# Four early panels instead of three: new group order, shared score rows, a re-homed accumulation buffer, and a re-spaced plan for the final stage

A Trainium2 kernel in raw Bass, reviewed for correctness before it was run.

## The reference

~~~python
import numpy as np
import jax
import jax.numpy as jnp
def _softmax(x, axis=-1):
    return jax.nn.softmax(x, axis=axis)
def _gelu(x):
    return jax.nn.gelu(x, approximate=True)
def _silu(x):
    return jax.nn.silu(x)
def _sigmoid(x):
    return jax.nn.sigmoid(x)
def _layernorm(x, axis=-1, eps=1e-5):
    m = jnp.mean(x, axis=axis, keepdims=True)
    v = jnp.var(x, axis=axis, keepdims=True)
    return (x - m) / jnp.sqrt(v + eps)
def _scatter_add(tgt, idx, src, axis=0):
    return tgt.at[idx].add(src)
def _segment_sum(src, seg, n):
    return jax.ops.segment_sum(src, seg, n)
kernel_name = 'mk_adj_resnorm_d2_adj_128_c4228a'
def setup_inputs(seed: int = 0):
    np.random.seed(seed)
    _w = jnp.asarray
    def _rec_inputs():
        import jax
        import jax.numpy as jnp
        _gk = jax.random.key(seed)
        x = -0.000929 + 1 * jax.random.normal(jax.random.fold_in(_gk, 1), (8192, 128), jnp.float32)
        _w = (1.0 + jnp.arange(8192, dtype=jnp.float32)) ** -0.5
        _w = _w / _w.mean()
        _pij = jnp.clip(0.000976562 * _w[:, None] * _w[None, :], 0.0, 1.0)
        _a = jax.random.uniform(jax.random.fold_in(_gk, 2), (8192, 8192)) < _pij
        _a = jnp.logical_or(_a, jnp.eye(8192, dtype=bool))
        _af = _a.astype(jnp.float32)
        _af = _af * jax.random.uniform(jax.random.fold_in(_gk, 3), (8192, 8192), jnp.float32, 0.05, 1)
        adj = _af
        return x, adj
    x, adj = _rec_inputs()
    def _L0_gnn_setup():
        import jax, jax.numpy as jnp
        import numpy as np
        N = 8192
        H = 128
        key = jax.random.key(seed)
        k_x, k_A, k_W = jax.random.split(key, 3)
        x = jax.random.normal(k_x, (N, H), dtype=jnp.float32)
        A = jax.random.uniform(k_A, (N, N), dtype=jnp.float32)
        alpha = jnp.array([0.5], dtype=jnp.float32)
        bound = 1.0 / np.sqrt(H)
        W = jax.random.uniform(k_W, (H, H), dtype=jnp.float32, minval=-bound, maxval=bound)
        b = jnp.zeros((H,), dtype=jnp.float32)
        t = jnp.zeros((1,), dtype=jnp.float32)
        return {'t': t, 'x': x, 'A': A, 'alpha': alpha, 'W': W, 'b': b}
    _L0_gnn_all = _L0_gnn_setup()
    _L0_gnn_in = {k: v for k, v in _L0_gnn_all.items() if k in ('t', 'alpha', 'W', 'b', )}
    del _L0_gnn_all
    def _L1_gnn_setup():
        import jax, jax.numpy as jnp
        import numpy as np
        MIN_NORM = 1e-15
        PROJ_EPS = 1e-05
        C = 1.0
        def artanh(x):
            x = jnp.clip(x, -1.0 + 1e-07, 1.0 - 1e-07)
            return 0.5 * (jnp.log1p(x) - jnp.log1p(-x))
        def logmap0(p, c):
            sqrt_c = c ** 0.5
            norm = jnp.maximum(jnp.linalg.norm(p, axis=-1, keepdims=True), MIN_NORM)
            return p * (artanh(sqrt_c * norm) / (sqrt_c * norm))
        def expmap0(u, c):
            sqrt_c = c ** 0.5
            norm = jnp.maximum(jnp.linalg.norm(u, axis=-1, keepdims=True), MIN_NORM)
            return jnp.tanh(sqrt_c * norm) * u / (sqrt_c * norm)
        def proj(x, c):
            norm = jnp.maximum(jnp.linalg.norm(x, axis=-1, keepdims=True), MIN_NORM)
            maxnorm = (1.0 - PROJ_EPS) / c ** 0.5
            return jnp.where(norm > maxnorm, x / norm * maxnorm, x)
        def dense_att(x, adj, w, b):
            d = x.shape[-1]
            s_left = x @ w[:d]
            s_right = x @ w[d:]
            score = jax.nn.sigmoid(s_left[:, None] + s_right[None, :] + b[0])
            return adj * score
        key = jax.random.key(seed)
        k1, k2, k3, k4 = jax.random.split(key, 4)
        n, d = (8192, 128)
        x = jax.random.normal(k1, (n, d), jnp.float32) * 0.01
        adj = (jax.random.uniform(k2, (n, n), jnp.float32) < 0.005).astype(jnp.float32)
        std = 1.0 / np.sqrt(2 * d)
        w_par = jax.random.normal(k3, (2 * d,), jnp.float32) * std
        w_chi = jax.random.normal(k4, (2 * d,), jnp.float32) * std
        b_par = jnp.zeros((1,), jnp.float32)
        b_chi = jnp.zeros((1,), jnp.float32)
        return {'x': x, 'adj': adj, 'w_par': w_par, 'b_par': b_par, 'w_chi': w_chi, 'b_chi': b_chi}
    _L1_gnn_all = _L1_gnn_setup()
    _L1_gnn_in = {k: v for k, v in _L1_gnn_all.items() if k in ('w_par', 'b_par', 'w_chi', 'b_chi', )}
    del _L1_gnn_all
    return {
        "x": x,
        "adj": adj,
        "L0_gnn_t": _L0_gnn_in["t"],
        "L0_gnn_alpha": _L0_gnn_in["alpha"],
        "L0_gnn_W": _L0_gnn_in["W"],
        "L0_gnn_b": _L0_gnn_in["b"],
        "L1_gnn_w_par": _L1_gnn_in["w_par"],
        "L1_gnn_b_par": _L1_gnn_in["b_par"],
        "L1_gnn_w_chi": _L1_gnn_in["w_chi"],
        "L1_gnn_b_chi": _L1_gnn_in["b_chi"],
    }
def reference(x, adj, L0_gnn_t, L0_gnn_alpha, L0_gnn_W, L0_gnn_b, L1_gnn_w_par, L1_gnn_b_par, L1_gnn_w_chi, L1_gnn_b_chi):
    import jax
    import jax.numpy as jnp
    def _L0_gnn_ref(t, x, A, alpha, W, b):
        import jax, jax.numpy as jnp
        import numpy as np
        N = 8192
        H = 128
        a = alpha[0]
        A_prime = a * A
        diag = jnp.diagonal(A_prime) + (1.0 - a)
        A_prime = A_prime.at[jnp.arange(N), jnp.arange(N)].set(diag)
        out_degree = A_prime.sum(axis=1)
        inv_deg = jnp.where(out_degree == 0.0, 0.0, 1.0 / out_degree)
        x = inv_deg[:, None] * A_prime @ x
        x = x @ W.T + b
        return jax.nn.relu(x)
    def _L1_gnn_ref(x, adj, w_par, b_par, w_chi, b_chi):
        import jax, jax.numpy as jnp
        import numpy as np
        MIN_NORM = 1e-15
        PROJ_EPS = 1e-05
        C = 1.0
        def artanh(x):
            x = jnp.clip(x, -1.0 + 1e-07, 1.0 - 1e-07)
            return 0.5 * (jnp.log1p(x) - jnp.log1p(-x))
        def logmap0(p, c):
            sqrt_c = c ** 0.5
            norm = jnp.maximum(jnp.linalg.norm(p, axis=-1, keepdims=True), MIN_NORM)
            return p * (artanh(sqrt_c * norm) / (sqrt_c * norm))
        def expmap0(u, c):
            sqrt_c = c ** 0.5
            norm = jnp.maximum(jnp.linalg.norm(u, axis=-1, keepdims=True), MIN_NORM)
            return jnp.tanh(sqrt_c * norm) * u / (sqrt_c * norm)
        def proj(x, c):
            norm = jnp.maximum(jnp.linalg.norm(x, axis=-1, keepdims=True), MIN_NORM)
            maxnorm = (1.0 - PROJ_EPS) / c ** 0.5
            return jnp.where(norm > maxnorm, x / norm * maxnorm, x)
        def dense_att(x, adj, w, b):
            d = x.shape[-1]
            s_left = x @ w[:d]
            s_right = x @ w[d:]
            score = jax.nn.sigmoid(s_left[:, None] + s_right[None, :] + b[0])
            return adj * score
        x_tangent = logmap0(x, C)
        adj_att_par = dense_att(x_tangent, adj, w_par, b_par)
        adj_att_chi = dense_att(x_tangent, adj.T, w_chi, b_chi)
        support_t = adj_att_chi @ x_tangent + adj_att_par @ x_tangent
        return proj(expmap0(support_t, C), C)
    x = _layernorm(x + _L0_gnn_ref(L0_gnn_t, x, adj, L0_gnn_alpha, L0_gnn_W, L0_gnn_b), axis=-1)
    x = _layernorm(x + _L1_gnn_ref(x, adj, L1_gnn_w_par, L1_gnn_b_par, L1_gnn_w_chi, L1_gnn_b_chi), axis=-1)
    return x
_drawn_inputs = setup_inputs
def setup_inputs(seed=0):
    import zlib
    import numpy as np
    out = dict(_drawn_inputs(seed))
    spreads = {'L0_gnn_b': (0.0, 0.1)}
    factors = {'L1_gnn_w_par': 3.801, 'L1_gnn_w_chi': 4.306}
    for name, (base, spread) in spreads.items():
        noise = np.random.default_rng([zlib.crc32(name.encode()), seed]).standard_normal(out[name].shape)
        drawn = base * np.exp(spread * noise) if base else spread * noise
        out[name] = jnp.asarray(drawn.astype(out[name].dtype))
    for name, factor in factors.items():
        out[name] = (out[name] * factor).astype(out[name].dtype)
    return out
~~~

## The kernel before

This version passed the check below.

Parts that the change does not touch are left out, as marked.

~~~python
from contextlib import ExitStack
import concourse.bass as bass
from concourse import mybir
F32 = mybir.dt.float32
ALU = mybir.AluOpType
ACT = mybir.ActivationFunctionType
N = 8192
P = 128
D = 128
BP = 1024
NPAN = N // BP
TPP = BP // P
BANK = 512
GC = 512
GT = GC // P
NG = N // GC
TURNED = 0
LN_EPS = 1e-5
MIN_NORM = 1e-15
CLIP = 1.0 - 1e-7
MAXNORM = 1.0 - 1e-5
CH = 2 * BP
UPP = N // P
PPP = UPP // 2
PAIRS = NPAN * PPP
EARLY = 3
RING = 7
EXTRA = 3
CB = 3
KB = 3
SB = 3
PE_LAG = 2
(T_EVAC, T_FOLD, T_DEG, T_INV, T_LIN, T_RES, T_STATS, T_STD, T_RSTD, T_X1, T_SQ, T_NRM, T_LOGA, T_LN, T_FAC, T_XT,
 T_TURN, T_XTT, T_PRP, T_PRCR, T_ROWS, T_COPY, T_LOADL) = (0, 0, 1, 2, 4, 6, 7, 8, 9, 10, 11, 12, 13, 14, 15, 16,
                                                           18, 18, 19, 20, 22, 23, 25)
T_LOADX, T_SCALEX = 25, 29
T_UNITS = 22
T_OWN = 27
LATE_PE = {2: T_DEG, 6: T_LIN, 27: T_TURN, 31: T_PRP, 34: T_ROWS}
LATE_ACT = {14: T_STD, 17: T_X1, 19: T_SQ, 21: T_NRM, 24: T_LN, 27: T_XT, 32: T_XTT, 39: T_COPY}
LATE_DVE = {5: T_INV, 10: T_RES, 11: T_STATS, 14: T_RSTD, 21: T_LOGA, 24: T_FAC, 34: T_PRCR}
def early_groups():
    groups = []
    for a in range(NPAN - 1):
        for p in range(min(EARLY, a + 1)):
            groups.append((p, range(0 if p == a else a * TPP, (a + 1) * TPP), a))
    return groups
def plan():
    unit_at, units, ends, waiting = {}, [], [], []
    groups = early_groups()
    for k, (p, tiles, a) in enumerate(groups):
        for jt in tiles:
            waiting.append((k, p, jt, (a + 1) * PPP + (T_OWN if p == a else T_UNITS)))
    for g in range(PAIRS):
        if waiting and waiting[0][3] <= g:
            k, p, jt, _ = waiting.pop(0)
            unit_at[g] = len(units)
            units.append((k, p, jt))
    n_early = len(units)
    units += [(k, p, jt) for k, p, jt, _ in waiting]
    order = []
    for k in range(EARLY, NPAN):
        order.append((k, range(UPP)))
        if k - EARLY < EARLY:
            order.append((k - EARLY, range((NPAN - 1) * TPP, UPP)))
    for p, tiles in order:
        if len(tiles) == UPP:
            own = range(p * TPP, (p + 1) * TPP)
            rest = [jt for jt in tiles if jt not in own]
            tiles = rest + list(own) if p < NPAN - 1 else rest[:24] + list(own) + rest[24:]
        groups.append((p, tiles, NPAN - 1))
        units += [(len(groups) - 1, p, jt) for jt in tiles]
    for n, (k, _, _) in enumerate(units):
        if n + 1 == len(units) or units[n + 1][0] != k:
            ends.append(n)
    return unit_at, units, n_early, groups, ends
UNIT_AT, UNIT, N_EARLY, GROUPS, ENDS = plan()
UNITS = len(UNIT)
GROUP_START = {0: 0} | {ENDS[k - 1] + 1: k for k in range(1, len(ENDS))}
LATE0 = N_EARLY
TURN = 4
BLOCK = [n for n in range(N_EARLY, UNITS) if UNIT[n][1] >= EARLY and UNIT[n][2] // TPP == UNIT[n][1]]
OWN = [n for i, n in enumerate(BLOCK) if i % TPP < TURN]
OWN_AT = {n: i for i, n in enumerate(OWN)}
BLOCK_AT = {n: i // TPP for i, n in enumerate(BLOCK)}
def is_first(n):
    return n in GROUP_START
def is_end(n):
    return ENDS[UNIT[n][0]] == n
def finals():
    out, base = [], {}
    for k, (p, tiles, a) in enumerate(GROUPS):
        if a == NPAN - 1:
            base[p] = ENDS[k] + 1
    for p in range(EARLY, NPAN):
        out.append((p, base[p]))
        if p - EARLY < EARLY:
            out.append((p - EARLY, base[p] + 34))
    return out
FINALS = finals()
FIN_OF = {p: k for k, (p, _) in enumerate(FINALS)}
F_EVAC, F_SQUARE, F_NORMS, F_NORMS_SLOT, F_ROOT, F_FLOOR, F_INV, F_RSTD, F_SHIFT, F_TANH, F_MAPPED, F_INV2, F_SCALES, \
    F_NORM, F_TURN, F_SLOT, F_ADD, F_STATS, F_AGGR = 3, 4, 4, 6, 7, 8, 9, 9, 11, 12, 13, 14, 16, 14, 16, 18, 19, 20, 28
F_EPS = 30
F_STORE = 36
L_ROOT, L_RSTD, L_SHIFT, L_NORM = 34, 36, 37, 40
F_STEPS = 9
def f_steps(k, i):
    return k * F_STEPS + i
SLOT_TWO, SLOT_THREE = LATE0, LATE0 + 41
def slot_plan():
    plans = {"unit": {}, "norms": {}, "final": {}}
    holder = {0: ("layer 0", 0), 1: ("passage", 0), 2: None}
    starts = {b + F_NORMS_SLOT: ("norms", k) for k, (_, b) in enumerate(FINALS)}
    starts |= {b + F_SLOT: ("final", k) for k, (_, b) in enumerate(FINALS)}
    uses = []
    for n in range(UNITS):
        if n in starts:
            uses.append(starts[n] + (n,))
        uses.append(("unit", n, n))
    uses += [("norms", len(FINALS) - 1, UNITS), ("final", len(FINALS) - 1, UNITS)]
    last = 2
    for kind, i, n in uses:
        if n < SLOT_TWO:
            s = 2
        elif n < SLOT_THREE:
            s = 0 if last == 2 else 2
        else:
            s = (last + 1) % SB
        last = s
        plans[kind][i] = (s, holder[s])
        holder[s] = (kind, i)
    return plans["unit"], plans["norms"], plans["final"]
SLOT_OF_UNIT, SLOT_OF_NORMS, SLOT_OF_FINAL = slot_plan()
ROWS_GONE = max(k for k, (p, _, a) in enumerate(GROUPS) if p == 2 and a < NPAN - 1)
def load_plan():
    kinds = []
    for g in range(PAIRS):
        kinds.append(("pair", g))
        if g in UNIT_AT and UNIT_AT[g] % 2 == 0:
            kinds += [("nat", UNIT_AT[g] // 2), ("trn", UNIT_AT[g] // 2)]
    late = len(kinds)
    for c in range((N_EARLY + 1) // 2, UNITS // 2):
        if 2 * c not in BLOCK_AT:
            kinds += [("nat", c), ("trn", c)]
        elif 2 * c - 2 not in BLOCK_AT:
            kinds += [("nat", c + i) for i in range(TPP // 2)]
            kinds += [("trn", c + i) for i in range(TURN // 2, TPP // 2)]
    entries, held, count, out = list(range(RING)), {}, {}, []
    for i, (kind, j) in enumerate(kinds):
        if i == late + RING - 1:
            entries = list(range(RING, RING + EXTRA)) + entries
        if kind == "nat" and 2 * j == (ENDS[ROWS_GONE] + 16) // 2 * 2:
            entries.insert(0, RING + EXTRA)
        e = entries.pop(0)
        entries.append(e)
        count[e] = count.get(e, 0) + 1
        out.append((kind, j, e, held.get(e), count[e]))
        held[e] = (kind, j)
    return out
LOADS = load_plan()
LOAD_OF = {(kind, j): (e, c) for kind, j, e, _, c in LOADS}
def row_plan():
    out, use, end_of = {}, [0, 0, 0], [None, None, None]
    buf = 0
    for k, (p, tiles, a) in enumerate(GROUPS):
        if a < NPAN - 1:
            b = p
            if (p, "early") not in out:
                use[b] += 1
                out[(p, "early")] = (b, use[b], None)
        else:
            b = buf % 2
            buf += 1
            use[b] += 1
            out[k] = (b, use[b], end_of[b])
        end_of[b] = ENDS[k]
    return out
ROWS_OF = row_plan()
def rows_of(n):
    k, p, _ = UNIT[n]
    return ROWS_OF[(p, "early")] if GROUPS[k][2] < NPAN - 1 else ROWS_OF[k]
def evac_plan():
    pair_of = {n: g for g, n in UNIT_AT.items()}
    at_pair, at_unit = {}, {}
    for k, (p, _, a) in enumerate(GROUPS):
        if a == NPAN - 1:
            continue
        e = ENDS[k]
        if e in pair_of and pair_of[e] + 3 < PAIRS:
            at_pair[pair_of[e] + 3] = k
        elif e < N_EARLY:
            at_unit[N_EARLY + 1] = k
        else:
            at_unit[e + 4] = k
    return at_pair, at_unit
EVAC_AT_PAIR, EVAC_AT_UNIT = evac_plan()
ADDED = [sum(p < EARLY and p < a < NPAN - 1 for p, _, a in GROUPS[:k]) for k in range(len(GROUPS))]
ADDED_ALL = ADDED[-1]
ROW_LOAD_AT = {}
for _k, (_p, _t, _a) in enumerate(GROUPS):
    if _a == NPAN - 1:
        ROW_LOAD_AT.setdefault(ROWS_OF[_k][2] + 2, []).append(_k)
MORE = LATE0 + 16
def buffer_of(n, few):
    if n < MORE:
        return n % few, n - few if n >= few else None
    k = (n - MORE) % (few + 1)
    return (few, n - few - 1 if n > MORE else None) if k == 0 else ((MORE + k - 1) % few, n - few - 1)
APART = {n for n in range(MORE + 8, UNITS) if n % 8 == 2 and n not in OWN_AT}
SUMS = [n + 1 - sum(m in APART for m in range(n + 1)) for n in range(UNITS)]
LAST_OF_EARLY = {ENDS[k]: k for k, (p, _, a) in enumerate(GROUPS) if p < EARLY and a == NPAN - 1}
GROUP_OF_FINAL = [max(k for k, (q, _, _) in enumerate(GROUPS) if q == p) for p, _ in FINALS]
def adj_resnorm_kernel(nc, x_g, xT, g_blk, a_blk, WT, b_row, alpha, w_par, b_par, w_chi, b_chi, out):
    with ExitStack() as ctx:
        def sb(name, shape):
            return ctx.enter_context(nc.sbuf_tensor(name, shape, F32))
        def sem(name):
            return ctx.enter_context(nc.semaphore(name))
        ring = sb("ring", [P, RING * CH])
        xA = sb("xA", [P, N])
        xtA = sb("xtA", [P, N])
        acc = sb("acc", [P, EARLY * BP])
        scores = sb("scores", [P, 3, 2, BP])
        chi_few = sb("chi", [P, CB, BP])
        keys_few = sb("keys", [P, KB, BP])
        dsum = sb("dsum", [P, 2 * BP])
        yb = sb("yb", [P, BP])
        taken = sb("taken", [P, BP])
        res = sb("res", [P, BP])
        xTt = yb
        rows = xTt[0:TPP, 0:2 * P]
        prcr = sb("prcr", [P, UPP * 2])
        ones = sb("ones", [P, 1])
        ident = sb("ident", [P, P])
        WTs = sb("WTs", [P, D])
        w4 = sb("w4", [P, 4])
        scored = sb("scored", [P, 2 * TPP])
        bpc = sb("bpc", [P, 2])
        bpc2 = sb("bpc2", [P, 2 * TPP])
        bb = sb("bb", [P, D])
        alph = sb("alph", [P, 1])
        oma = sb("oma", [P, 1])
        epsc = sb("epsc", [P, 1])
        mv = sb("mv", [P, TPP, 2])
        bst = sb("bst", [P, TPP, 6])
        small = sb("small", [P, 20, TPP])
        (std, rstd, ss, nrm, nrm2, clp, om, rom, tt2, uu, lnu, um1, zz, ums, l1p,
         dg, sf, rc, inv, mb) = [small[:, k, :] for k in range(20)]
        fs = sb("fs", [P, 12, UPP])
        mvf = sb("mvf", [P, UPP, 2])
        bstf = sb("bstf", [P, TPP, 6])
        s_n, s_nm, s_th, s_rn, s_s1, s_n2, s_s, s_sd, s_rs, s_mb, s_fac, s_e = [fs[:, k, :] for k in range(12)]
        uT = dsum[:, 0:BP]
        sqT = dsum[:, BP:2 * BP]
        x1f = [yb, res]
        def entry(e):
            if e == RING + EXTRA:
                return scores[:, 2, :, :].rearrange("p k c -> p (k c)")
            return ring[:, e * CH:(e + 1) * CH] if e < RING else xA[:, (e - RING) * CH:(e - RING + 1) * CH]
        def chi(n):
            b, _ = buffer_of(n, CB)
            return chi_few[:, b, :] if b < CB else xA[:, EXTRA * CH:EXTRA * CH + BP]
        def keys(n):
            return keys_few[:, n % KB, :]
        own_par = [taken[:, :], xA[:, EXTRA * CH + BP:EXTRA * CH + 2 * BP]]
        def natural_of_own(n, k):
            return loaded("nat", (BLOCK[BLOCK_AT[n] * TPP] + k) // 2), k % 2
        def loaded(kind, j):
            e, c = LOAD_OF[(kind, j)]
            return entry(e), r_in[e], 16 * c
        def columns(t, k):
            at = k // 2 * 2 * P + k % 2
            return t[:, at:at + 2 * P - 1:2]
        def half(t, n):
            return t[:, (n % 2) * BP:(n % 2 + 1) * BP]
        ps = [ctx.enter_context(nc.psum_tensor(f"ps{k}", [P, CH], F32)) for k in range(2)]
        slots = [ps[0][:, 0:BP], ps[0][:, BP:CH], ps[1][:, 0:BP]]
        Y, E = slots[0], slots[1]
        outp = ps[1][:, BP:CH]
        plcl_d = nc.dram_tensor("plcl_d", [2, N], F32)
        const_in = sem("const_in")
        ident_ready = sem("ident_ready")
        oma_ready = sem("oma_ready")
        bpc2_ready = sem("bpc2_ready")
        x_in = [sem(f"x_in{G}") for G in range(NG)]
        r_in = [sem(f"r_in{e}") for e in range(RING + EXTRA + 1)]
        l_in = [sem(f"l_in{k}") for k in range(3)]
        l0_used = sem("l0_used")
        deg_added = sem("deg_added")
        folded = sem("folded")
        deg_ready = sem("deg_ready")
        dve_step = sem("dve_step")
        inv_ready = sem("inv_ready")
        xT_in = sem("xT_in")
        xTs_scaled = sem("xTs_scaled")
        y_evac = sem("y_evac")
        h_ready = sem("h_ready")
        res_ready = sem("res_ready")
        var_ready = sem("var_ready")
        std_ready = sem("std_ready")
# ... lines 302 to 316 left out
        rows_out = sem("rows_out")
        c_ready = sem("c_ready")
        p_ready = sem("p_ready")
        own_turned = sem("own_turned")
        m1_ready = sem("m1_ready")
        m2_ready = sem("m2_ready")
        k_ready = sem("k_ready")
        kt_used = sem("kt_used")
        out_evac = sem("out_evac")
        acc_added = sem("acc_added")
        uT_ready = sem("uT_ready")
        norms_ready = sem("norms_ready")
# ... lines 329 to 344 left out
        N_CONST = 9
        def slot_free(eng, before):
            kind, i = before
            if kind == "unit" and i in APART:
                eng.wait_ge(m1_ready, i + 1)
            elif kind == "unit":
                eng.wait_ge(k_ready, SUMS[i])
            elif kind == "norms":
                eng.wait_ge(f_norm, i + 1)
            elif kind == "final":
                eng.wait_ge(v_ready, i + 1)
            elif kind == "layer 0":
                eng.wait_ge(y_evac, NPAN)
            else:
                eng.wait_ge(rows_ready, NPAN)
                eng.wait_ge(prcr_ready, NPAN)
        block = ctx.enter_context(nc.Block())
        @block.sync
        def _(sp):
            def wait_free(e, before):
                if before is None:
                    if e == RING + EXTRA:
                        sp.wait_ge(c_ready, ENDS[ROWS_GONE] + 1)
                        sp.wait_ge(p_ready, ENDS[ROWS_GONE] + 1)
                    elif e >= RING:
                        sp.wait_ge(l0_used, PAIRS)
                    return
                kind, j = before
                if kind == "pair":
                    sp.wait_ge(l0_used, j + 1)
                    sp.wait_ge(deg_added, j + 1)
                elif kind == "trn":
                    sp.wait_ge(m1_ready, 2 * j + 2)
                else:
                    sp.wait_ge(m2_ready, 2 * j + 2)
                    if 2 * j in BLOCK_AT:
                        sp.wait_ge(own_turned, (BLOCK_AT[2 * j] + 1) * TURN)
            def store(k):
                p, _ = FINALS[k]
                sp.wait_ge(o_ready, k + 1)
                sp.dma_start(out[p * BP:(p + 1) * BP, :].rearrange("(c p t) d -> p c (t d)", p=P, t=2),
                             x1f[k % 2][:, :].rearrange("p (c e) -> p c e", e=2 * D)).then_inc(out_done, 16)
            for kind, j, e, before, _ in LOADS:
                if kind == "pair":
                    r, q = divmod(j, PPP)
                    src = g_blk[q // 4, r, (q % 4) * 2 * P:(q % 4 + 1) * 2 * P, :]
                else:
                    n = 2 * j
                    _, p, jt = UNIT[n]
                    at = jt % TPP * P
                    src = (g_blk if kind == "trn" else a_blk)[jt // TPP, p, at:at + 2 * P, :]
                    if kind == "nat":
                        for k, (_, b) in enumerate(FINALS):
                            if n == b + F_STORE and k > 0:
                                store(k - 1)
                if kind == "pair" and j in (2, 4):
                    sp.wait_ge(x_in[j // 2 - 1], 64)
                wait_free(e, before)
                sp.dma_start(entry(e), src.rearrange("(p t) c -> p (t c)", t=2)).then_inc(r_in[e], 16)
            store(NPAN - 2)
            half_panel = TPP // 2 * P
            for h, there, count in ((0, o_ready, NPAN), (1, o_half, 1)):
                at = (NPAN - 1) * BP + h * half_panel
                sp.wait_ge(there, count)
                sp.dma_start(out[at:at + half_panel, :].rearrange("(c p t) d -> p c (t d)", p=P, t=2),
                             x1f[(NPAN - 1) % 2][:, h * half_panel:(h + 1) * half_panel]
                             .rearrange("p (c e) -> p c e", e=2 * D)).then_inc(out_done, 16)
            sp.wait_ge(out_done, 16 * (NPAN + 1))
        @block.gpsimd
        def _(pool):
# ... lines 415 to 417 left out
            pool.wait_ge(ident_ready, 3)
            pool.affine_select(out=ident[:, :], in_=ident[:, :], compare_op=ALU.not_equal, fill=1.0, base=0,
                               pattern=[[-1, P]], channel_multiplier=1).then_inc(ident_ready, 1)
            def fold(r):
                pool.wait_ge(deg_added, (r + 1) * PPP)
                pool.tensor_tensor(out=dsum[:, 0:BP], in0=dsum[:, 0:BP], in1=dsum[:, BP:2 * BP],
                                   op=ALU.add).then_inc(folded, 1)
            def second_product(n):
                t, here, count = loaded("nat", n // 2)
                pool.wait_ge(here, count)
                pool.wait_ge(c_ready, n + 1)
                pool.tensor_tensor(out=chi(n), in0=chi(n), in1=half(t, n),
                                   op=ALU.mult).then_inc(m2_ready, 1)
            def add_taken(k):
                p, _, a = GROUPS[k]
                if a == p:
                    return
                at = acc[:, p * BP:(p + 1) * BP]
                pool.wait_ge(out_evac, k + 1)
                pool.tensor_tensor(out=at, in0=taken[:, :], in1=at, op=ALU.add).then_inc(acc_added, 1)
            def norm_floor(k):
                at = slice(k * TPP, (k + 1) * TPP)
                pool.wait_ge(f_norm, k + 1)
                pool.tensor_scalar(s_nm[:, at], s_n[:, at], MIN_NORM, None, ALU.max).then_inc(f_step, 1)
            def mapped_norm(k):
                at = slice(k * TPP, (k + 1) * TPP)
                pool.wait_ge(f_step, f_steps(k, 2))
                pool.wait_ge(f_tanh, k + 1)
                pool.tensor_tensor(out=s_s1[:, at], in0=s_th[:, at], in1=s_rn[:, at], op=ALU.mult).then_inc(f_step, 1)
                pool.wait_ge(f_step, f_steps(k, 3))
                pool.tensor_tensor(out=s_n2[:, at], in0=s_s1[:, at], in1=s_n[:, at], op=ALU.mult).then_inc(f_step, 1)
                pool.wait_ge(f_step, f_steps(k, 4))
                pool.tensor_scalar(s_n2[:, at], s_n2[:, at], MIN_NORM, None, ALU.max).then_inc(f_step, 1)
                pool.tensor_tensor(out=s_s1[:, at], in0=s_s1[:, at], in1=factors(k), op=ALU.mult).then_inc(f_step, 1)
            def factors(k):
                p, _ = FINALS[k]
                return s_fac[:, p * TPP:(p + 1) * TPP]
            def epsilon(k):
                at = slice(k * TPP, (k + 1) * TPP)
                pool.tensor_tensor(out=s_e[:, at], in0=factors(k), in1=factors(k), op=ALU.mult).then_inc(e_ready, 1)
                pool.wait_ge(e_ready, 2 * k + 1)
                pool.tensor_scalar(s_e[:, at], s_e[:, at], LN_EPS, None, ALU.mult).then_inc(e_ready, 1)
            def add_epsilon(k):
                at = slice(k * TPP, (k + 1) * TPP)
                pool.wait_ge(e_ready, 2 * k + 2)
                pool.wait_ge(fvar_ready, k + 1)
                pool.tensor_tensor(out=s_e[:, at], in0=mvf[:, at, 1], in1=s_e[:, at], op=ALU.add).then_inc(ve_ready, 1)
            def scales(k):
                at = slice(k * TPP, (k + 1) * TPP)
                pool.wait_ge(f_step, f_steps(k, 7))
                pool.tensor_scalar(s_s[:, at], s_s[:, at], MAXNORM, 1.0, ALU.mult, ALU.min).then_inc(f_step, 1)
                pool.wait_ge(f_step, f_steps(k, 8))
                pool.tensor_tensor(out=s_s[:, at], in0=s_s1[:, at], in1=s_s[:, at], op=ALU.mult).then_inc(f_step, 1)
            def shift(k):
# ... lines 472 to 474 left out
                pool.wait_ge(mb_raw, k + 1)
                pool.tensor_scalar(s_mb[:, at], s_mb[:, at], -1.0, None, ALU.mult).then_inc(bias_ready, 1)
            def final(k, i):
                if i == F_FLOOR:
# ... lines 479 to 498 left out
            for n in range(N_EARLY, UNITS):
# ... lines 500 to 503 left out
                second_product(n)
                if n in EVAC_AT_UNIT:
                    add_taken(EVAC_AT_UNIT[n])
            k = NPAN - 1
            norm_floor(k)
# ... lines 509 to 514 left out
        def _(act):
# ... lines 516 to 522 left out
            def scale_xT(r):
                act.wait_ge(xT_in, 16 * (r + 1))
                act.wait_ge(oma_ready, 1)
                act.activation(yb[:, :], yb[:, :], ACT.Copy, scale=oma[:, 0:1]).then_inc(xTs_scaled, 1)
            def deviation(r):
                act.wait_ge(var_ready, r + 1)
# ... lines 529 to 541 left out
                ins.then_inc(ss_ready, 1)
            def norms(r):
                act.wait_ge(ss_ready, r + 1)
                act.activation(nrm, ss, ACT.Sqrt).then_inc(nrm_ready, 1)
            def logarithm(r):
                act.wait_ge(u_ready, r + 1)
                act.activation(lnu, uu, ACT.Ln).then_inc(ln_ready, 1)
            def tangent(r):
                act.wait_ge(fac_ready, r + 1)
                for k in range(TPP):
                    at = r * BP + k * D
                    ins = act.activation(xtA[:, at:at + D], res[:, k * D:(k + 1) * D], ACT.Copy, scale=s_fac[:, r * TPP + k:r * TPP + k + 1])
                ins.then_inc(xt_ready, 1)
            def copy_turned_tangent(r):
                act.wait_ge(xTp_ready, r + 1)
                act.wait_ge(ss_ready, r + 1)
                act.activation(xTt[:, :], E, ACT.Copy).then_inc(xTt_ready, 1)
            def copy_rows(r):
                act.wait_ge(rowp_ready, r + 1)
                act.activation(rows.rearrange("a (p t) -> a t p", t=2),
                               E[0:TPP, 0:2 * P].rearrange("a (t p) -> a t p", t=2), ACT.Copy).then_inc(rows_ready, 1)
                act.wait_ge(rows_ready, r + 1)
                for k in range(2):
                    act.dma_start(plcl_d[k, r * BP:(r + 1) * BP].rearrange("(c e) -> c e", e=2 * P),
                                  rows[k * TPP // 2:(k + 1) * TPP // 2, :]).then_inc(rows_out, 16)
            def load_rows(p, b):
                act.wait_ge(rows_out, 32 * (p + 1))
                for k in range(2):
                    act.dma_start(scores[:, b, k, :], plcl_d[k:k + 1, p * BP:(p + 1) * BP].to_broadcast([P, BP])) \
                        .then_inc(l_in[b], 16)
            def passage(r, tick):
                if tick == T_LOADX and r + 1 < NPAN:
                    load_xT(r + 1)
                if tick == T_SCALEX and r + 1 < NPAN:
                    scale_xT(r + 1)
                if tick == T_STD:
                    deviation(r)
                if tick == T_X1:
                    normalise(r)
                if tick == T_SQ:
                    squares(r)
                if tick == T_NRM:
                    norms(r)
                if tick == T_LN:
                    logarithm(r)
                if tick == T_XT:
                    tangent(r)
                if tick == T_XTT:
                    copy_turned_tangent(r)
                if tick == T_COPY:
                    copy_rows(r)
                if tick == T_LOADL and r < EARLY:
                    load_rows(r, r)
            def sigmoids(n):
                k, p, jt = UNIT[n]
                row, c, _ = rows_of(n)
                act.wait_ge(l_in[row], 32 * c)
                act.wait_ge(prcr_ready, jt // TPP + 1)
                b, before = buffer_of(n, CB)
                if before in APART:
                    act.wait_ge(kt_used, before + 1)
                elif before is not None:
                    act.wait_ge(k_ready, SUMS[before])
                elif b == CB:
                    act.wait_ge(l0_used, PAIRS)
                    act.wait_ge(res_ready, NPAN)
                act.activation(chi(n), scores[:, row, 1, :], ACT.Sigmoid,
                               bias=prcr[:, 2 * jt + 1:2 * jt + 2]).then_inc(c_ready, 1)
                if n in OWN_AT:
                    i = OWN_AT[n]
                    if i >= 2:
                        act.wait_ge(m1_ready, OWN[i - 2] + 1)
                    elif i == 1:
                        act.wait_ge(l0_used, PAIRS)
                        act.wait_ge(res_ready, NPAN)
                    else:
                        act.wait_ge(acc_added, ADDED_ALL)
                    dst = own_par[i % 2]
                else:
                    s, before = SLOT_OF_UNIT[n]
                    if before is not None:
                        slot_free(act, before)
                    dst = slots[s]
                act.activation(dst, scores[:, row, 0, :], ACT.Sigmoid,
                               bias=prcr[:, 2 * jt:2 * jt + 1]).then_inc(p_ready, 1)
            def next_rows(k):
                b, _, e = ROWS_OF[k]
                act.wait_ge(c_ready, e + 1)
                act.wait_ge(p_ready, e + 1)
                load_rows(GROUPS[k][0], b)
            def take_out(k):
                p, _, a = GROUPS[k]
                act.wait_ge(kt_used, ENDS[k] + 1)
                if a == p:
                    act.activation(acc[:, p * BP:(p + 1) * BP], outp, ACT.Copy).then_inc(out_evac, 1)
                else:
                    act.wait_ge(acc_added, ADDED[k])
                    act.activation(taken[:, :], outp, ACT.Copy).then_inc(out_evac, 1)
            def evacuate(k):
                _, b = FINALS[k]
                act.wait_ge(kt_used, b)
                act.wait_ge(uT_ready, k)
                act.activation(uT, outp, ACT.Copy).then_inc(out_evac, 1)
            def evacuate_early_panel(k):
                p, _, _ = GROUPS[k]
                act.wait_ge(kt_used, ENDS[k] + 1)
                act.activation(acc[:, p * BP:(p + 1) * BP], outp, ACT.Copy).then_inc(out_evac, 1)
            def square(k):
                p, _ = FINALS[k]
                act.wait_ge(out_evac, GROUP_OF_FINAL[k] + 1)
                act.wait_ge(norms_ready, k)
                act.activation(sqT, uT if p >= EARLY else acc[:, p * BP:(p + 1) * BP], ACT.Square).then_inc(sq_ready, 1)
            def norm(k):
                at = slice(k * TPP, (k + 1) * TPP)
# ... lines 656 to 665 left out
            def final_normalise(k, i):
# ... lines 667 to 670 left out
                ins = act.activation(t, t, ACT.Identity, bias=s_mb[:, j:j + 1], scale=s_rs[:, j:j + 1])
                if i == (TPP - 1 if k < NPAN - 1 else TPP // 2 - 1):
                    ins.then_inc(o_ready, 1)
            def final(k, step):
                if step == F_EVAC and FINALS[k][0] >= EARLY:
                    evacuate(k)
                if step == F_SQUARE:
# ... lines 678 to 682 left out
                if step == F_TANH:
                    tanh(k)
                if k > 0 and F_NORM <= step < F_NORM + TPP:
                    final_normalise(k - 1, step - F_NORM)
                if k == NPAN - 2:
# ... lines 688 to 749 left out
        def _(dve):
# ... lines 751 to 755 left out
            def degree_sums(g):
# ... lines 757 to 767 left out
                dve.wait_ge(deg_added, g)
                dve.tensor_tensor(out=dsum[:, :], in0=dsum[:, :], in1=t, op=ALU.add).then_inc(deg_added, 1)
            def evacuate_y(r):
                dve.wait_ge(l0_used, (r + 1) * PPP)
                dve.wait_ge(xTs_scaled, r + 1)
                dve.scalar_tensor_tensor(out=yb[:, :], in0=Y, scalar=alph[:, 0:1], in1=yb[:, :],
                                         op0=ALU.mult, op1=ALU.add).then_inc(y_evac, 1)
            def inverse_degrees(r):
                dve.wait_ge(deg_ready, r + 1)
# ... lines 777 to 781 left out
            def residual(r):
# ... lines 783 to 789 left out
                dve.scalar_tensor_tensor(out=res[:, :], in0=res[:, :], scalar=0.0, in1=xA[:, r * BP:(r + 1) * BP],
                                         op0=ALU.max, op1=ALU.add).then_inc(res_ready, 1)
            def statistics(r):
                dve.wait_ge(res_ready, r + 1)
                for k in range(TPP):
                    ins = dve.bn_stats(bst[:, k, :], res[:, k * D:(k + 1) * D])
# ... lines 796 to 804 left out
            def log_map_argument(r):
# ... lines 806 to 810 left out
                step(dve.scalar_tensor_tensor(out=tt2, in0=clp, scalar=2.0, in1=rom, op0=ALU.mult, op1=ALU.mult))
                dve.tensor_scalar(uu, tt2, 1.0, None, ALU.add).then_inc(u_ready, 1)
            def log_map_factor(r):
                dve.wait_ge(ln_ready, r + 1)
# ... lines 815 to 823 left out
            def row_biases(r):
# ... lines 825 to 827 left out
                dve.tensor_tensor(out=prcr[:, r * 2 * TPP:(r + 1) * 2 * TPP].rearrange("p (k s) -> p k s", s=2),
                                  in0=four[:, :, 2:4], in1=bpc2.rearrange("p (k s) -> p k s", s=2),
                                  op=ALU.add).then_inc(prcr_ready, 1)
                dve.tensor_copy(scored.rearrange("p (s k) -> p k s", s=2), four[:, :, 0:2]).then_inc(scored_ready, 1)
            def passage(r, tick):
                if tick == T_INV:
                    inverse_degrees(r)
# ... lines 835 to 846 left out
            def first_product(n):
# ... lines 848 to 851 left out
                else:
                    t, here, count = loaded("trn", n // 2)
                    dve.wait_ge(here, count)
                    other = half(t, n)
                dve.wait_ge(p_ready, n + 1)
                if n in APART:
                    dve.wait_ge(kt_used, n - KB + 1)
                dve.tensor_tensor(out=keys(n) if n in APART else s, in0=s, in1=other, op=ALU.mult).then_inc(m1_ready, 1)
            def key(n):
                if n in APART:
# ... lines 862 to 866 left out
                dve.tensor_tensor(out=keys(n), in0=slots[SLOT_OF_UNIT[n][0]], in1=chi(n),
                                  op=ALU.add).then_inc(k_ready, 1)
            def norm_inverse(k, i):
                at = slice(k * TPP, (k + 1) * TPP)
# ... lines 871 to 923 left out
            def constants():
                dve.wait_ge(const_in, 16 * N_CONST)
                dve.tensor_scalar(oma[:, :], alph[:, :], -1.0, 1.0, ALU.mult, ALU.add).then_inc(oma_ready, 1)
                dve.wait_ge(oma_ready, 1)
                for k in range(TPP):
# ... lines 929 to 966 left out
        def _(pe):
            def pair(g):
# ... lines 969 to 975 left out
                for tt in range(2):
                    tile = 2 * q + tt
                    for h in range(BP // BANK):
                        ins = pe.matmul(Y[:, h * BANK:(h + 1) * BANK], xA[:, tile * D:(tile + 1) * D],
                                        t[:, tt * BP + h * BANK:tt * BP + (h + 1) * BANK],
                                        start=(tile == 0), stop=(tile == UPP - 1))
                ins.then_inc(l0_used, 1)
            def degrees(r):
                pe.wait_ge(folded, r + 1)
# ... lines 985 to 994 left out
            def turn_tangent(r):
                pe.wait_ge(xt_ready, r + 1)
                pe.wait_ge(res_ready, r + 1)
                for k in range(TPP):
                    at = r * BP + k * D
# ... lines 1000 to 1006 left out
            def row_scores(r):
# ... lines 1008 to 1011 left out
                ins.then_inc(rowp_ready, 1)
            def passage(r, tick):
                if tick == T_DEG:
                    degrees(r)
# ... lines 1016 to 1023 left out
            def products(n):
                k, p, jt = UNIT[n]
                begins = is_first(n)
                if begins:
                    pe.wait_ge(out_evac, k)
                if begins and p < EARLY and GROUPS[k][2] == NPAN - 1:
                    begins = False
                    pe.wait_ge(acc_added, ADDED_ALL)
                    for h in range(BP // BANK):
                        at = p * BP + h * BANK
# ... lines 1034 to 1065 left out
            def turn(k):
                p, b = FINALS[k]
                pe.wait_ge(out_evac, GROUP_OF_FINAL[k] + 1)
                s, before = SLOT_OF_FINAL[k]
                slot_free(pe, before)
# ... lines 1071 to 1099 left out
def kernel(x, adj, L0_gnn_t, L0_gnn_alpha, L0_gnn_W, L0_gnn_b, L1_gnn_w_par, L1_gnn_b_par, L1_gnn_w_chi, L1_gnn_b_chi):
# ... lines 1101 to 1117 left out
    args = [nc.dram_tensor(k, v.shape, mybir.dt.from_np(v.dtype), kind="ExternalInput").ap() for k, v in arrays.items()]
    out = nc.dram_tensor("out_0", (N, D), F32, kind="ExternalOutput").ap()
# ... lines 1120 to 1123 left out
~~~

## The change

The change lets a fourth panel start its layer-1 products while layer 0 is still streaming, so that more of the second layer's work hides behind the first. SBUF for the larger `acc` comes from dropping `taken`: evacuated partial sums go to the last panel of `xtA` until shortly before its tangent is written, and to the last panel of `xA` afterwards. Four early panels share three score-row buffers by reloading rows when the holder changes, and the third row buffer later becomes an extra chi buffer and an own-parent buffer. The final stages of the early panels are queued two at a time behind panels 4 and 5, 27 units apart.

~~~diff
--- before.py
+++ after.py
@@ -22,12 +22,13 @@
 CH = 2 * BP
 UPP = N // P
 PPP = UPP // 2
 PAIRS = NPAN * PPP
-EARLY = 3
+EARLY = 4
 RING = 7
 EXTRA = 3
 CB = 3
+CB_MORE = 2
 KB = 3
 SB = 3
 PE_LAG = 2
 (T_EVAC, T_FOLD, T_DEG, T_INV, T_LIN, T_RES, T_STATS, T_STD, T_RSTD, T_X1, T_SQ, T_NRM, T_LOGA, T_LN, T_FAC, T_XT,
@@ -38,12 +39,14 @@
 T_OWN = 27
 LATE_PE = {2: T_DEG, 6: T_LIN, 27: T_TURN, 31: T_PRP, 34: T_ROWS}
 LATE_ACT = {14: T_STD, 17: T_X1, 19: T_SQ, 21: T_NRM, 24: T_LN, 27: T_XT, 32: T_XTT, 39: T_COPY}
 LATE_DVE = {5: T_INV, 10: T_RES, 11: T_STATS, 14: T_RSTD, 21: T_LOGA, 24: T_FAC, 34: T_PRCR}
+EARLY_ORDER = {4: (3, 2, 1, 0), 6: (2, 3, 1, 0)}
+ENDS_BEHIND = {4: (0, 1), 5: (2, 3)}
 def early_groups():
     groups = []
     for a in range(NPAN - 1):
-        for p in range(min(EARLY, a + 1)):
+        for p in EARLY_ORDER.get(a, range(min(EARLY, a + 1))):
             groups.append((p, range(0 if p == a else a * TPP, (a + 1) * TPP), a))
     return groups
 def plan():
     unit_at, units, ends, waiting = {}, [], [], []
@@ -60,10 +63,10 @@
     units += [(k, p, jt) for k, p, jt, _ in waiting]
     order = []
     for k in range(EARLY, NPAN):
         order.append((k, range(UPP)))
-        if k - EARLY < EARLY:
-            order.append((k - EARLY, range((NPAN - 1) * TPP, UPP)))
+        for p in ENDS_BEHIND.get(k, ()):
+            order.append((p, range((NPAN - 1) * TPP, UPP)))
     for p, tiles in order:
         if len(tiles) == UPP:
             own = range(p * TPP, (p + 1) * TPP)
             rest = [jt for jt in tiles if jt not in own]
@@ -93,10 +96,10 @@
         if a == NPAN - 1:
             base[p] = ENDS[k] + 1
     for p in range(EARLY, NPAN):
         out.append((p, base[p]))
-        if p - EARLY < EARLY:
-            out.append((p - EARLY, base[p] + 34))
+        for i, q in enumerate(ENDS_BEHIND.get(p, ())):
+            out.append((q, base[p] + 27 * (i + 1)))
     return out
 FINALS = finals()
 FIN_OF = {p: k for k, (p, _) in enumerate(FINALS)}
 F_EVAC, F_SQUARE, F_NORMS, F_NORMS_SLOT, F_ROOT, F_FLOOR, F_INV, F_RSTD, F_SHIFT, F_TANH, F_MAPPED, F_INV2, F_SCALES, \
@@ -131,9 +134,8 @@
         plans[kind][i] = (s, holder[s])
         holder[s] = (kind, i)
     return plans["unit"], plans["norms"], plans["final"]
 SLOT_OF_UNIT, SLOT_OF_NORMS, SLOT_OF_FINAL = slot_plan()
-ROWS_GONE = max(k for k, (p, _, a) in enumerate(GROUPS) if p == 2 and a < NPAN - 1)
 def load_plan():
     kinds = []
     for g in range(PAIRS):
         kinds.append(("pair", g))
@@ -149,10 +151,8 @@
     entries, held, count, out = list(range(RING)), {}, {}, []
     for i, (kind, j) in enumerate(kinds):
         if i == late + RING - 1:
             entries = list(range(RING, RING + EXTRA)) + entries
-        if kind == "nat" and 2 * j == (ENDS[ROWS_GONE] + 16) // 2 * 2:
-            entries.insert(0, RING + EXTRA)
         e = entries.pop(0)
         entries.append(e)
         count[e] = count.get(e, 0) + 1
         out.append((kind, j, e, held.get(e), count[e]))
@@ -160,27 +160,26 @@
     return out
 LOADS = load_plan()
 LOAD_OF = {(kind, j): (e, c) for kind, j, e, _, c in LOADS}
 def row_plan():
-    out, use, end_of = {}, [0, 0, 0], [None, None, None]
-    buf = 0
+    out, use, holder, end_of = {}, [0, 0, 0], [None, None, None], [None, None, None]
+    late = 0
     for k, (p, tiles, a) in enumerate(GROUPS):
         if a < NPAN - 1:
-            b = p
-            if (p, "early") not in out:
-                use[b] += 1
-                out[(p, "early")] = (b, use[b], None)
+            b = p % 3
         else:
-            b = buf % 2
-            buf += 1
+            late += 1
+            b = late % 2
+        fetched = None
+        if holder[b] != p:
             use[b] += 1
-            out[k] = (b, use[b], end_of[b])
-        end_of[b] = ENDS[k]
+            fetched = end_of[b]
+        out[k] = (b, use[b], fetched)
+        holder[b], end_of[b] = p, ENDS[k]
     return out
 ROWS_OF = row_plan()
 def rows_of(n):
-    k, p, _ = UNIT[n]
-    return ROWS_OF[(p, "early")] if GROUPS[k][2] < NPAN - 1 else ROWS_OF[k]
+    return ROWS_OF[UNIT[n][0]]
 def evac_plan():
     pair_of = {n: g for g, n in UNIT_AT.items()}
     at_pair, at_unit = {}, {}
     for k, (p, _, a) in enumerate(GROUPS):
@@ -196,18 +195,22 @@
     return at_pair, at_unit
 EVAC_AT_PAIR, EVAC_AT_UNIT = evac_plan()
 ADDED = [sum(p < EARLY and p < a < NPAN - 1 for p, _, a in GROUPS[:k]) for k in range(len(GROUPS))]
 ADDED_ALL = ADDED[-1]
+TAKEN_LATE = [k for n, k in EVAC_AT_UNIT.items() if n >= LATE0 + 16]
+ADDED_BEFORE_TANGENT = ADDED[min(TAKEN_LATE)]
 ROW_LOAD_AT = {}
 for _k, (_p, _t, _a) in enumerate(GROUPS):
-    if _a == NPAN - 1:
+    if ROWS_OF[_k][2] is not None:
         ROW_LOAD_AT.setdefault(ROWS_OF[_k][2] + 2, []).append(_k)
-MORE = LATE0 + 16
-def buffer_of(n, few):
+ROWS_GONE = max(k for k, (p, _, a) in enumerate(GROUPS) if p == 2 and a < NPAN - 1)
+MORE = ENDS[ROWS_GONE] + 8
+def chi_buffer(n):
     if n < MORE:
-        return n % few, n - few if n >= few else None
-    k = (n - MORE) % (few + 1)
-    return (few, n - few - 1 if n > MORE else None) if k == 0 else ((MORE + k - 1) % few, n - few - 1)
+        return n % CB, n - CB if n >= CB else None
+    k = (n - MORE) % (CB + CB_MORE)
+    before = n - CB - CB_MORE
+    return (CB + k, before if before >= MORE else None) if k < CB_MORE else ((MORE + k - CB_MORE) % CB, before)
 APART = {n for n in range(MORE + 8, UNITS) if n % 8 == 2 and n not in OWN_AT}
 SUMS = [n + 1 - sum(m in APART for m in range(n + 1)) for n in range(UNITS)]
 LAST_OF_EARLY = {ENDS[k]: k for k, (p, _, a) in enumerate(GROUPS) if p < EARLY and a == NPAN - 1}
 GROUP_OF_FINAL = [max(k for k, (q, _, _) in enumerate(GROUPS) if q == p) for p, _ in FINALS]
@@ -225,9 +228,8 @@
         chi_few = sb("chi", [P, CB, BP])
         keys_few = sb("keys", [P, KB, BP])
         dsum = sb("dsum", [P, 2 * BP])
         yb = sb("yb", [P, BP])
-        taken = sb("taken", [P, BP])
         res = sb("res", [P, BP])
         xTt = yb
         rows = xTt[0:TPP, 0:2 * P]
         prcr = sb("prcr", [P, UPP * 2])
@@ -254,17 +256,19 @@
         uT = dsum[:, 0:BP]
         sqT = dsum[:, BP:2 * BP]
         x1f = [yb, res]
         def entry(e):
-            if e == RING + EXTRA:
-                return scores[:, 2, :, :].rearrange("p k c -> p (k c)")
             return ring[:, e * CH:(e + 1) * CH] if e < RING else xA[:, (e - RING) * CH:(e - RING + 1) * CH]
         def chi(n):
-            b, _ = buffer_of(n, CB)
-            return chi_few[:, b, :] if b < CB else xA[:, EXTRA * CH:EXTRA * CH + BP]
+            b, _ = chi_buffer(n)
+            if b < CB:
+                return chi_few[:, b, :]
+            return xA[:, EXTRA * CH:EXTRA * CH + BP] if b == CB else scores[:, 2, 1, :]
         def keys(n):
             return keys_few[:, n % KB, :]
-        own_par = [taken[:, :], xA[:, EXTRA * CH + BP:EXTRA * CH + 2 * BP]]
+        own_par = [scores[:, 2, 0, :], xA[:, EXTRA * CH + BP:EXTRA * CH + 2 * BP]]
+        def taken(k):
+            return own_par[1] if k in TAKEN_LATE else xtA[:, (NPAN - 1) * BP:N]
         def natural_of_own(n, k):
             return loaded("nat", (BLOCK[BLOCK_AT[n] * TPP] + k) // 2), k % 2
         def loaded(kind, j):
             e, c = LOAD_OF[(kind, j)]
@@ -283,9 +287,9 @@
         ident_ready = sem("ident_ready")
         oma_ready = sem("oma_ready")
         bpc2_ready = sem("bpc2_ready")
         x_in = [sem(f"x_in{G}") for G in range(NG)]
-        r_in = [sem(f"r_in{e}") for e in range(RING + EXTRA + 1)]
+        r_in = [sem(f"r_in{e}") for e in range(RING + EXTRA)]
         l_in = [sem(f"l_in{k}") for k in range(3)]
         l0_used = sem("l0_used")
         deg_added = sem("deg_added")
         folded = sem("folded")
@@ -362,12 +366,9 @@
         @block.sync
         def _(sp):
             def wait_free(e, before):
                 if before is None:
-                    if e == RING + EXTRA:
-                        sp.wait_ge(c_ready, ENDS[ROWS_GONE] + 1)
-                        sp.wait_ge(p_ready, ENDS[ROWS_GONE] + 1)
-                    elif e >= RING:
+                    if e >= RING:
                         sp.wait_ge(l0_used, PAIRS)
                     return
                 kind, j = before
                 if kind == "pair":
@@ -433,9 +434,9 @@
                 if a == p:
                     return
                 at = acc[:, p * BP:(p + 1) * BP]
                 pool.wait_ge(out_evac, k + 1)
-                pool.tensor_tensor(out=at, in0=taken[:, :], in1=at, op=ALU.add).then_inc(acc_added, 1)
+                pool.tensor_tensor(out=at, in0=taken(k), in1=at, op=ALU.add).then_inc(acc_added, 1)
             def norm_floor(k):
                 at = slice(k * TPP, (k + 1) * TPP)
                 pool.wait_ge(f_norm, k + 1)
                 pool.tensor_scalar(s_nm[:, at], s_n[:, at], MIN_NORM, None, ALU.max).then_inc(f_step, 1)
@@ -547,8 +548,10 @@
                 act.wait_ge(u_ready, r + 1)
                 act.activation(lnu, uu, ACT.Ln).then_inc(ln_ready, 1)
             def tangent(r):
                 act.wait_ge(fac_ready, r + 1)
+                if r == NPAN - 1:
+                    act.wait_ge(acc_added, ADDED_BEFORE_TANGENT)
                 for k in range(TPP):
                     at = r * BP + k * D
                     ins = act.activation(xtA[:, at:at + D], res[:, k * D:(k + 1) * D], ACT.Copy, scale=s_fac[:, r * TPP + k:r * TPP + k + 1])
                 ins.then_inc(xt_ready, 1)
@@ -589,20 +592,23 @@
                 if tick == T_XTT:
                     copy_turned_tangent(r)
                 if tick == T_COPY:
                     copy_rows(r)
-                if tick == T_LOADL and r < EARLY:
+                if tick == T_LOADL and r < 3:
                     load_rows(r, r)
             def sigmoids(n):
                 k, p, jt = UNIT[n]
                 row, c, _ = rows_of(n)
                 act.wait_ge(l_in[row], 32 * c)
                 act.wait_ge(prcr_ready, jt // TPP + 1)
-                b, before = buffer_of(n, CB)
+                b, before = chi_buffer(n)
                 if before in APART:
                     act.wait_ge(kt_used, before + 1)
                 elif before is not None:
                     act.wait_ge(k_ready, SUMS[before])
+                elif b > CB:
+                    act.wait_ge(c_ready, ENDS[ROWS_GONE] + 1)
+                    act.wait_ge(p_ready, ENDS[ROWS_GONE] + 1)
                 elif b == CB:
                     act.wait_ge(l0_used, PAIRS)
                     act.wait_ge(res_ready, NPAN)
                 act.activation(chi(n), scores[:, row, 1, :], ACT.Sigmoid,
@@ -611,12 +617,12 @@
                     i = OWN_AT[n]
                     if i >= 2:
                         act.wait_ge(m1_ready, OWN[i - 2] + 1)
                     elif i == 1:
-                        act.wait_ge(l0_used, PAIRS)
-                        act.wait_ge(res_ready, NPAN)
+                        act.wait_ge(acc_added, ADDED_ALL)
                     else:
-                        act.wait_ge(acc_added, ADDED_ALL)
+                        act.wait_ge(c_ready, ENDS[ROWS_GONE] + 1)
+                        act.wait_ge(p_ready, ENDS[ROWS_GONE] + 1)
                     dst = own_par[i % 2]
                 else:
                     s, before = SLOT_OF_UNIT[n]
                     if before is not None:
@@ -635,9 +641,12 @@
                 if a == p:
                     act.activation(acc[:, p * BP:(p + 1) * BP], outp, ACT.Copy).then_inc(out_evac, 1)
                 else:
                     act.wait_ge(acc_added, ADDED[k])
-                    act.activation(taken[:, :], outp, ACT.Copy).then_inc(out_evac, 1)
+                    if k in TAKEN_LATE:
+                        act.wait_ge(l0_used, PAIRS)
+                        act.wait_ge(res_ready, NPAN)
+                    act.activation(taken(k), outp, ACT.Copy).then_inc(out_evac, 1)
             def evacuate(k):
                 _, b = FINALS[k]
                 act.wait_ge(kt_used, b)
                 act.wait_ge(uT_ready, k)
~~~

## The check

The check is the build for the chip, then a run in the instruction-level simulator with its race detector on. The run must end, and the outputs must be finite and agree with the reference within bounds. The ways it can end:

A. it passes
B. a data race: two accesses to the same memory (SBUF, PSUM or DRAM) that nothing orders, a PSUM bank conflict among them
C. a semaphore race: a wait that different increments can meet, or an increment or clear that is not ordered with a wait and can change what the wait sees
D. deadlock or hang: instructions wait on each other for ever, whether the build finds the cycle, the simulator stops, or the run times out
E. NaN or inf turns up in an output or on the way
F. wrong values: finite, but they differ from the reference by more than the check allows
G. a read of memory that was never written or still holds another tile's data, or an access out of bounds
H. the build refuses the kernel: no space, an operand or instruction that the hardware rules do not allow, or a check of the builder such as low-precision accumulation
I. the chip stops the program with an error

## The review, before the run

**Plan in numbers.** Early groups hold 224 units. At most one unit per pair from g=59, with pairs left empty while no tiles are ready, puts 170 of them beside layer 0, so `N_EARLY` = `LATE0` = 170. The late groups are p4 224–287, p0 288–295, p1 296–303, p5 304–367, p2 368–375, p3 376–383, p6 384–447 and p7 448–511.

**SBUF space.** `acc` grows by 4 KiB per partition and `taken` gives 4 KiB back. The total is unchanged.

**Score rows.** Buffer 0 alternates between p0 and p3. Its reloads in the early groups fall at units 81, 137, 169 and 209, each behind `c_ready`/`p_ready` of the old holder's last unit (79, 135, 167, 207).
- Unit 81 runs at pair 167. Panel 3's rows leave around pair 151, so `rows_out >= 128` is reachable.
- The `l_in` counts match `32 * c`, including p0's late group, which reuses load 5 without a fetch.
- The ACT loop that consumes `ROW_LOAD_AT` is not shown. The old plan already had key 153 below its `N_EARLY` of 154, so the pair loop evidently handles such keys.

**taken.** `TAKEN_LATE` is groups 16–21, at units 187–227.
- Groups 14 and 15 (units 171 and 179) still use `xtA`. `tangent(7)`, around unit 197, waits for `ADDED_BEFORE_TANGENT` = 12, and those adds come earlier in both engines' order.
- The late ones wait `l0_used` and `res_ready` before writing `xA`'s last panel.
- Reuse of the buffer is ordered by `acc_added >= ADDED[k]`. `ADDED_ALL` = 18 covers every add.

**own_par and chi.** `own_par[1]` waits `ADDED_ALL`, which implies the dropped waits. `own_par[0]` and chi buffer 4 wait for unit 199, the last reader of row buffer 2. `MORE` = 207, and the five-buffer rotation hands over correctly: 209 follows 204, 210 follows 205, 211 follows 206, and 212 follows 207.

**Load ring.** Ten entries suffice. A block needs six, and each waits on chunks that precede the block.

**APART.** It starts at 218. `first_product(218)` needs only units up to 215, so it does not close a cycle with the take-out at 219.

**Final stage and stores: least trust.** `finals()` now gives `base[p] + 27 * (i + 1)`. Every base is a multiple of 8, so FINALS starts at 288, 315, 342, 368, 395, 422, 448 and 512. Two of these are odd.

The store is issued from the load loop, which the change leaves alone. There `n = 2 * j`, and the test is `if n == b + F_STORE and k > 0: store(k - 1)` with `F_STORE = 36`. `n` is always even.
- b=315 asks for n=351, and b=395 asks for n=431. Neither occurs.
- Matches remain at 378, 404, 458 and 484, giving stores 1, 2, 4 and 5.
- `store(NPAN - 2)` and the two half-panel stores follow.
- `store(0)` (panel 4) and `store(3)` (panel 5) are never emitted.

That makes seven DMAs of 16, so `out_done` can reach only 112. The sync engine ends on `sp.wait_ge(out_done, 16 * (NPAN + 1))`, which is 144 and cannot be met.

In the old plan the offset was 34 and every base was even (232, 266, 304, …). It issued six stores in the loop plus three after it, which is exactly 144.

The stall probably comes earlier. `x1f[k % 2]` alternates two buffers, so final 2 must wait for final 0's store, presumably through `out_done`. If DVE or PE takes that wait around unit 361, later units stop. The sync engine then cannot reach the load for n=378, because an earlier load needs products from units near 367. Either way the program never ends.

A race ahead of that point looks unlikely, since every re-homed buffer has a named wait. The missing stores add no unordered access.

Chances: A 3%, B 5%, C 2%, D 84%, E 1%, F 2%, G 2%, H 1%, I 0%.

Forecast: D

## The result

The version deadlocked.

~~~text
DeadlockException: Deadlock detected!
simulate(): machine quiescent with 15 timeline(s) still parked — deadlock:
  core 0 I-11466: parked on SemWait { wait: SyncWait { sync_type: semaphore, id: 188, ant_name: Some("out_done"), wait_mode: sem_ge_imm, wait_value: Some(16), wait_reg: None }, receive_overhead_ns: 7 }
  core 0 I-11467: parked on DeviceAcquire { device: Engine { engine: DVE, component: WAIT_STAGE }, role: OTHER, parts: DeviceParts { mask: 65535, mode: 0 } }
  core 0 I-11468: parked on DeviceAcquire { device: Engine { engine: DVE, component: WAIT_STAGE }, role: OTHER, parts: DeviceParts { mask: 65535, mode: 0 } }
  core 0 I-11469: parked on DeviceAcquire { device: Engine { engine: DVE, component: WAIT_STAGE }, role: OTHER, parts: DeviceParts { mask: 65535, mode: 0 } }
  core 0 I-11470: parked on DeviceAcquire { device: Engine { engine: DVE, component: WAIT_STAGE }, role: OTHER, parts: DeviceParts { mask: 65535, mode: 0 } }
  core 0 I-11471: parked on DeviceAcquire { device: Engine { engine: DVE, component: WAIT_STAGE }, role: OTHER, parts: DeviceParts { mask: 65535, mode: 0 } }
  core 0 I-11472: parked on DeviceAcquire { device: Engine { engine: DVE, component: WAIT_STAGE }, role: OTHER, parts: DeviceParts { mask: 65535, mode: 0 } }
  core 0 I-11473: parked on DeviceAcquire { device: Engine { engine: DVE, component: WAIT_STAGE }, role: OTHER, parts: DeviceParts { mask: 65535, mode: 0 } }
  core 0 I-11475: parked on DeviceAcquire { device: Engine { engine: DVE, component: WAIT_STAGE }, role: OTHER, parts: DeviceParts { mask: 65535, mode: 0 } }
  core 0 I-1557: parked on SemWait { wait: SyncWait { sync_type: semaphore, id: 164, ant_name: Some("own_turned"), wait_mode: sem_ge_imm, wait_value: Some(8), wait_reg: None }, receive_overhead_ns: 0 }
  core 0 I-16043: parked on SemWait { wait: SyncWait { sync_type: semaphore, id: 180, ant_name: Some("v_ready"), wait_mode: sem_ge_imm, wait_value: Some(3), wait_reg: None }, receive_overhead_ns: 12 }
  core 0 I-3074: parked on SemWait { wait: SyncWait { sync_type: semaphore, id: 162, ant_name: Some("c_ready"), wait_mode: sem_ge_imm, wait_value: Some(365), wait_reg: None }, receive_overhead_ns: 35 }
  core 0 I-3076: parked on DeviceAcquire { device: Engine { engine: Pool, component: WAIT_STAGE }, role: OTHER, parts: DeviceParts { mask: 65535, mode: 0 } }
  core 0 I-6472: parked on SemWait { wait: SyncWait { sync_type: semaphore, id: 165, ant_name: Some("m1_ready"), wait_mode: sem_ge_imm, wait_value: Some(362), wait_reg: None }, receive_overhead_ns: 8 }
[cut]
~~~

## The repair

A later version passed the same check. Against the failing version:

~~~diff
--- before.py
+++ after.py
@@ -92,19 +92,19 @@
     return ENDS[UNIT[n][0]] == n
 def finals():
     out, base = [], {}
     for k, (p, tiles, a) in enumerate(GROUPS):
         if a == NPAN - 1:
             base[p] = ENDS[k] + 1
     for p in range(EARLY, NPAN):
         out.append((p, base[p]))
         for i, q in enumerate(ENDS_BEHIND.get(p, ())):
-            out.append((q, base[p] + 27 * (i + 1)))
+            out.append((q, base[p] + 28 + 26 * i))
     return out
 FINALS = finals()
 FIN_OF = {p: k for k, (p, _) in enumerate(FINALS)}
 F_EVAC, F_SQUARE, F_NORMS, F_NORMS_SLOT, F_ROOT, F_FLOOR, F_INV, F_RSTD, F_SHIFT, F_TANH, F_MAPPED, F_INV2, F_SCALES, \
     F_NORM, F_TURN, F_SLOT, F_ADD, F_STATS, F_AGGR = 3, 4, 4, 6, 7, 8, 9, 9, 11, 12, 13, 14, 16, 14, 16, 18, 19, 20, 28
 F_EPS = 30
 F_STORE = 36
 L_ROOT, L_RSTD, L_SHIFT, L_NORM = 34, 36, 37, 40
 F_STEPS = 9
~~~

## Why

**The fault.** `finals()` starts the early panels' final stages at `base[p] + 27 * (i + 1)`. With `base[4] = 288` and `base[5] = 368`, the eight starts are 288, 315, 342, 368, 395, 422, 448 and 512, so finals 1 and 4 start on odd units.

The unchanged sync loop emits stores only under `if n == b + F_STORE and k > 0:`. There `n = 2 * j`, and `F_STORE` is 36. Final 1 asks for 351 and final 4 for 431, which no even `n` equals. `store(0)` and `store(3)` (panels 4 and 5) are therefore never in the program.

Before the change, `base[p] + 34` gave 266, 338 and 410 on even bases. The six stores fell at 302, 340, 374, 412, 446 and 484.

**How the message arises.** Engines are identified by instruction numbers, which appear to run sync, Pool, ACT, DVE, PE, and, except for I-11466, by which visible line can make each wait.

- **DVE.** I-11466 wants `out_done` at 16. Final 2 starts at 342 and `F_ADD` is 19, which gives unit 361. It reuses `x1f[0]`, the buffer of final 0. The line itself is left out. Behind it in DVE order come the first product of unit 361 and, by inference, the third `v_ready`.
- **PE.** I-16043 wants `v_ready` at 3, which is `slot_free` for `("final", 2)`. Final 2 takes its slot just before unit 360. Units 360 and 361 take the other two slots, so unit 362 is the next user of that slot. PE's own-block transposes thus stop after 360 and 361, leaving `own_turned` at 4 + 2 = 6.
- **Sync.** I-1557 wants `own_turned` at 8, from `(BLOCK_AT[2 * j] + 1) * TURN` with block 1. The ring has ten entries. The load ten places after `nat` 180 is `nat` 186, so `n` = 372. In code order this precedes `n` = 378, where the first store that does exist, `store(1)`, would be issued. `out_done` is still 0.
- **ACT.** I-6472 wants `m1_ready` at 362. That is `sigmoids(363)`, with `OWN[i - 2]` = 361, waiting on the DVE product behind I-11466.
- **Pool.** I-3074 wants `c_ready` at 365, for unit 364, which ACT has not reached.

DVE waits for sync, sync for PE, and PE for DVE.

Had that cycle not closed, the end would still fail. Four stores in the loop and three after it make 7 × 16 = 112 against `sp.wait_ge(out_done, 16 * (NPAN + 1))`, which is 144. This point was not reached in the run.

**The repair.** Its one line, `base[p] + 28 + 26 * i`, moves 315 to 316 and 395 to 396. It leaves 342 and 422 where they were. The matches become 352, 378, 404, 432, 458 and 484, so six stores plus three give 144.

`store(0)` then stands at 352, ahead of `n` = 372. This cures the fault, because the missing transfers are now emitted. The equality test on even `n` is unchanged, so another odd offset would drop a store again. No other line differs. The re-homed `taken`, the score-row plan and the chi rotation passed as they stood.

**Not settled.** The DVE body that waits on `out_done` and the bodies that increment `v_ready` and `own_turned` are left out. Their places are inferred from the visible counts. The message is cut, with fourteen of fifteen parked timelines printed.

## On a chip

Yes: the two stores are absent from the instruction streams and the waits are ordinary semaphore waits, so the same cycle should stall a chip until the run times out. This rests on the code and on the Trainium skill's page "Debugging Trainium Hangs", which lists an unsatisfiable set of semaphore waits as a kernel-level cause of hangs; no chip run is shown.

## The review in hindsight

The review was right, and its cause is the one the repair removes. The deciding step was to compute every entry of `FINALS`, see that "Two of these are odd", and carry those numbers into an unchanged consumer where `n = 2 * j`. From there it counted 112 against 144. It also placed the likely earlier stall around unit 361 on the reuse of `x1f`, which the DVE wait for `out_done` at 16 bears out.

One detail was true but not the first wait to bind: `trn` 187, also ahead of `n` = 378, does need `m2_ready` at 368. The review said sync is held because "an earlier load needs products from units near 367". The parked wait is `own_turned` at 8, for the load at `n` = 372 that reuses the entry of `nat` 180. That load needs the transposes of units 360 to 363. The line `sp.wait_ge(own_turned, (BLOCK_AT[2 * j] + 1) * TURN)` together with the ten-entry rotation gives this exactly. The conclusion does not change.

## What to carry to other kernels

When a schedule offset changes, list the new absolute positions and follow each into every place that compares against them, including code the change leaves alone. An equality test inside a loop that visits only some values, here even `n`, silently drops any event that falls between them. Count the increments actually emitted against the final wait; here 112 against 144 shows the loss without tracing the engines.
